# A change to a kernel

A Trainium2 kernel in raw Bass. Each change is traced through the code before it is run; then its result is given, and at the end why.

## The inputs

From the reference program:

~~~python
kernel_name = 'mk_prb_d2_jaxref_r8_95a273'
~~~

The reference program's inputs, by name, type and shape:

~~~text
L0_attn_x: float32 [2, 1024, 256]
L0_attn_W_rvk: float32 [768, 256]
L0_attn_W_out: float32 [256, 256]
L0_attn_time_decay: float32 [256]
L0_attn_time_first: float32 [256]
L0_ffn_Wr: float32 [256, 4]
L0_ffn_br: float32 [4]
L0_ffn_Wg: float32 [4, 256, 1024]
L0_ffn_Wu: float32 [4, 256, 1024]
L0_ffn_Wd: float32 [4, 1024, 256]
L1_attn_block_values: float32 [128, 64, 64, 16]
L1_attn_cols: int32 [128]
L1_attn_rows: int32 [128]
L1_ffn_weight: float32 [256, 256]
L1_ffn_rram_variation: float32 [256, 256]
~~~

## The kernel

This version passes the check below. Parts that the changes do not touch are left out, as marked.

~~~python
from contextlib import ExitStack
import numpy as np
import concourse.bass as bass
from concourse import mybir
F32 = mybir.dt.float32
I32 = mybir.dt.int32
F32R = mybir.dt.float32r
ALU = mybir.AluOpType
ACT = mybir.ActivationFunctionType
AX = mybir.AxisListType
ds = bass.ds
P = 128
BATCH, SEQ, C = 2, 1024, 256
NT = BATCH * SEQ // P
KC = C // P
NE, FF = 4, 1024
# ... lines 17 to 22 stand in the diff
NROW = SEQ // BS
TAPS = KS // 2
# ... lines 25 to 27 left out
SUPERS = 4
MACROS = 2 * SUPERS
BW = KS * BS // 2
MW = 2 * BW
TRASH = MACROS * TAPS * 2
RING = 4
TH_X, TH_W, SC_W = 0.33, 0.2, 0.6
EPS = 1e-5
UNIT = 12
EXPS = 6
STATE = 5
RP = 6
def col_of(i):
    b, half, m = i // 8, (i % 8) // 4, i % 4
    return (2 * half + b) * QT + m * P
# ... lines 43 to 50 stand in the diff
            place[name] = -(-nc.sbuf_base // 32) * 32
            return ctx.enter_context(nc.sbuf_tensor(name, shape, dt))
        def over(name, base, first_col, cols_):
            return nc.alloc_sbuf_tensor_at(name, [P, cols_], F32R, offset=place[base] + 4 * first_col)[:, :]
        def bank(name):
            return ctx.enter_context(nc.psum_tensor(name, [P, 512], F32))
        def sem(name):
            return ctx.enter_context(nc.semaphore(name))
        per_e = 3 * KC * FF
        per_r = 3 * KC * QT
        assert 2 * per_r == per_e and ROUNDS == 4
        big = sb("big", [P, NE * per_e + per_r + STATE * (QT + 1) + 2 * QT])
        up_at, down_at = KC * FF, 2 * KC * FF
        kvr_loop = big[:, (NE - 1) * per_e:NE * per_e + per_r].rearrange("p (j c a t) -> p j c a t",
                                                                       j=ROUNDS - 1, c=KC, a=3)
        kvr0 = sb("kvr0", [P, 1, KC, 3, QT])
        at = 0
        def part(cols_):
            nonlocal at
            at += cols_
# ... lines 71 to 83 stand in the diff
        w2 = [w.rearrange("p (h j m) -> p h j m", h=2, j=TAPS)
              for w in (kvr0[:, :, :, :, :].rearrange("p a c q t -> p (a c q t)")[:, 0:2 * MW],
                        ring[:, :, :].rearrange("p n w -> p (n w)"), acc[:, 0:2 * MW], acc[:, 2 * MW:4 * MW])]
        xd = part(BATCH * (NROW // 2) * 3 * HW).rearrange("p (b i q k) -> p b i q k", b=BATCH, i=NROW // 2, q=3)
        w_sum = part((SUPERS - 1) * MW).rearrange("p (s j m) -> p s j m", s=SUPERS - 1, j=TAPS)
        spare = part(MW).rearrange("p (h j o) -> p h j o", h=2, j=TAPS)
        halved = part(2 * MW).rearrange("p (h j q o) -> p h j q o", h=2, j=TAPS, q=2)
        wk = big[:, NE * per_e:]
# ... lines 92 to 95 left out
        x1 = wk[:, 0:NT * C].rearrange("p (i c) -> p i c", i=NT)
        x1_rows = x1.rearrange("p (b r) c -> p b r c", b=BATCH)
        o1 = NT * C
        wout_sb = wk[:, o1:o1 + KC * C].rearrange("p (k c) -> p k c", k=KC)
        wt_sb = wk[:, o1 + 512:o1 + 1024].rearrange("p (k c) -> p k c", k=KC)
        rr_sb = wk[:, o1 + 1024:o1 + 1536].rearrange("p (k c) -> p k c", k=KC)
        h = sb("h", [P, FF])
# ... lines 103 to 111 stand in the diff
        br_sb = sb("br_sb", [P, NE])
        dec = sb("dec", [P, KC])
        wv = sb("wv", [P, KC])
        uv = sb("uv", [P, KC])
        carry = sb("carry", [P, KC, ROUNDS + 2, STATE])
        hs = sb("hs", [P, 2, KC])
        cab = sb("cab", [P, 2, KC])
# ... lines 119 to 125 stand in the diff
        not_before = th[:, 0, 2 * P:3 * P]
        new_token = th[:, 0, 384:448]
        new_expert = th[:, 0, 448:512]
        starts = sb("starts", [P, NT])
        tiles = sb("tiles", [P, LOADS])
        rows_i = sb("rows_i", [P, NBLK], I32)
        cols_i = sb("cols_i", [P, NBLK], I32)
        rc_i = sb("rc_i", [P, 2], I32)
        slot_i = sb("slot_i", [P, NBLK], I32)
        spill = sb("spill", [P, NBLK])
        lower = sb("lower", [P, 1])
        rp_i = sb("rp_i", [P, 2], I32)
        cp_i = sb("cp_i", [P, NBLK], I32)
        own_half = sb("own_half", [P, NBLK])
        srow_i = sb("srow_i", [P, MACROS], I32)
        scol_i = sb("scol_i", [P, MACROS], I32)
# ... lines 142 to 147 stand in the diff
        mv = sb("mv", [P, NT, 2])
        ve = sb("ve", [P, NT])
# ... lines 150 to 152 left out
        nmr = sb("nmr", [P, NT])
        xq = yg
        xqt_r = over("xqt_r", "tr", 0, NT * C).rearrange("p (k n) -> p k n", k=KC)
        wt_hi = over("wt_hi", "big", NE * per_e + o1 + 512, KC * C).rearrange("p (k c) -> p k c", k=KC)
        wt_lo = over("wt_lo", "th", 512, KC * C).rearrange("p (k c) -> p k c", k=KC)
        e2 = 2 * per_e
        x_hi = over("x_hi", "tr", 0, NT * P * KC).rearrange("p (k n) -> p k n", k=KC)
        x_lo = over("x_lo", "big", e2, NT * P * KC).rearrange("p (k n) -> p k n", k=KC)
        w_hi = over("w_hi", "big", e2 + NT * P * KC, KC * 3 * C).rearrange("p (k c) -> p k c", k=KC)
        w_lo = over("w_lo", "big", w_at, KC * 3 * C).rearrange("p (k c) -> p k c", k=KC)
        wr_2 = over("wr_2", "big", e2 + NT * P * KC + KC * 3 * C, KC * 2 * NE).rearrange("p (k e) -> p k e", k=KC)
        assert NT * P * KC + KC * 3 * C + KC * 2 * NE <= per_e
# ... lines 165 to 180 left out
        odd = key
        same = b2[:, 256:384]
        tmp = b2[:, 384:512]
# ... lines 184 to 193 left out
        py = bank("py")
# ... lines 195 to 205 left out
        s_zf = sem("s_zf")
        s_we = [sem(f"s_we{n}") for n in range(NE)]
        s_wt = sem("s_wt")
        s_k = sem("s_k")
# ... lines 210 to 230 left out
        s_gt = sem("s_gt")
        s_cv = sem("s_cv")
        s_sc = sem("s_sc")
        s_bk = [sem(f"s_bk{n}") for n in range(RING)]
        s_ba = sem("s_ba")
        s_xs = sem("s_xs")
# ... lines 237 to 241 left out
        s_h = sem("s_h")
        s_tr = sem("s_tr")
# ... lines 244 to 249 stand in the diff
        s_wk = sem("s_wk")
        s_ex = sem("s_ex")
        s_cu = sem("s_cu")
        s_hs = sem("s_hs")
        s_cab = sem("s_cab")
        s_l1 = sem("s_l1")
        s_gy = [sem(f"s_gy{n}") for n in range(4)]
# ... lines 257 to 280 left out
        s_ws = [sem(f"s_ws{n}") for n in range(SUPERS)]
        s_sp = sem("s_sp")
# ... lines 283 to 296 stand in the diff
            count = [0]
            def step(eng, ins):
                ins.then_inc(s, 1)
                count[0] += 1
                eng.wait_ge(s, count[0])
            return step
        E3_TILE = 9
        ROUND_TILES = 4
        LOOP = 2
        TAIL = LOOP + ROUND_TILES * (ROUNDS - 1)
        MAYBE = MT - 2
        def rest(eng, tile_, finish):
            used = eng.value_load(used_i[0:1, 0:1], min_val=NT, max_val=MT)
            def from_(s):
                if s == MT:
# ... lines 312 to 318 left out
        def skip_counts(eng, pairs_):
            for s_, now, _ in pairs_:
                eng.wait_ge(s_, now)
            for s_, _, more in pairs_:
                eng.sem_inc(s_, more)
        @block.sync
        def _(sp):
            def load_x(n):
                sp.dma_start(x_in[:, 4 * n:4 * n + 4, :], x_v[:, 4 * n:4 * n + 4, :]).then_inc(s_x[n], 16)
# ... lines 328 to 335 left out
            sp.dma_start(uv[:, :], first).then_inc(s_c, 16)
            sp.dma_start(rows_i[:, :], rows.partition_broadcast(P)).then_inc(s_c, 16)
# ... lines 338 to 348 stand in the diff
                from_ = (w_g, w_u, w_d)[part_][e]
                sp.dma_start(to.rearrange("p (k f) -> p k f", k=KF if part_ == 2 else KC),
                             from_.rearrange("(k p) f -> p k f", p=P)).then_inc(s_we[e], 16)
            def load_chunk(e, part_, q):
                w = big[:, e * per_e:(e + 1) * per_e]
                if part_ == 2:
                    to = w[:, down_at + q * 2 * C:down_at + (q + 1) * 2 * C].rearrange("p (k c) -> p k c", k=2)
                    from_ = w_d[e, q * 2 * P:(q + 1) * 2 * P, :].rearrange("(k p) c -> p k c", p=P)
                else:
                    k, at_ = q // 2, q % 2 * (FF // 2)
                    to = w[:, (up_at if part_ else 0) + k * FF + at_:][:, 0:FF // 2]
                    from_ = (w_u if part_ else w_g)[e, k * P:(k + 1) * P, at_:at_ + FF // 2]
                sp.dma_start(to, from_).then_inc(s_we[e], 16)
# ... lines 362 to 364 left out
            for n in range(RING):
                sp.dma_start(ring[:, n, :], blocks[n]).then_inc(s_bk[n], 16)
            sp.wait_ge(s_xo, NT)
            for q in range(3):
# ... lines 369 to 374 stand in the diff
                one = blocks[n:n + 1] if isinstance(n, int) else blocks[ds(n, 1)]
                sp.dma_start(ring[:, slot, :], one.rearrange("a p w -> p (a w)")).then_inc(s_bk[slot], 16)
            def refills_with(e, first_turn):
                for m in range(CHUNKS):
                    refill(RING * first_turn + m, m % RING)
                    load_chunk(e, m // 4, m % 4)
            def refills(a_, b_):
                with sp.Fori(a_, b_) as i:
                    for n in range(RING):
                        refill(RING * i + n, n)
            expert_here(0)
            refills(1, 2)
            sp.wait_ge(s_rv, RP * ROUNDS)
            refills_with(1, 2)
            refills(5, 6)
            expert_here(1)
            refills_with(2, 6)
            refills(9, 10)
            expert_here(2)
# ... lines 394 to 419 stand in the diff
                                     acc_slots[64 * half:64 * half + 64, 2 * s + col, :]).then_inc(s_ws[s], 16)
            sp.wait_ge(s_cv, 1)
            many = sp.value_load(pairs_i[0:1, 0:1], min_val=0, max_val=NBLK)
            with sp.If(many > SUPERS):
                sp.wait_ge(s_y, MT)
                with sp.Fori(0, NBLK) as n:
                    sp.wait_ge(s_sp, n + 1)
                    for col in range(2):
                        sp.dma_start(spare[64 * col:64 * col + 64, :, :, :].rearrange("p h j o -> p h (j o)"),
                                     blocks[ds(n, 1)].rearrange("a (h p) w -> (a p) h w", h=2)).then_inc(s_sd2, 16)
            for n in range(NT // 2):
                sp.wait_ge(s_fa, 2 * n + 2)
                sp.dma_start(out_v[:, 2 * n:2 * n + 2, :], x1[:, 2 * n:2 * n + 2, :]).then_inc(s_o, 16)
            sp.wait_ge(s_o, 16 * (NT // 2))
# ... lines 434 to 440 stand in the diff
            step(g, g.memset(lower[0:64, :], 0.0))
            step(g, g.memset(lower[64:128, :], 1.0))
            step(g, g.affine_select(out=ident[:, :], in_=ident[:, :], compare_op=ALU.not_equal, fill=1.0,
                                    base=0, pattern=[[-1, P]], channel_multiplier=1))
            step(g, g.affine_select(out=before[:, :], in_=ones[:, :], compare_op=ALU.is_gt, fill=0.0,
                                    base=0, pattern=[[1, P]], channel_multiplier=-1))
            step(g, g.affine_select(out=after, in_=ones[:, :], compare_op=ALU.is_gt, fill=0.0,
                                    base=0, pattern=[[-1, P]], channel_multiplier=1))
            step(g, g.iota(iota, pattern=[[1, P]], base=0, channel_multiplier=0,
                           allow_small_or_imprecise_dtypes=True))
            step(g, g.iota(iota_r, pattern=[[-1, P]], base=P, channel_multiplier=0,
                           allow_small_or_imprecise_dtypes=True))
            step(g, g.iota(starts[:, :], pattern=[[P, NT]], base=0, channel_multiplier=0,
                           allow_small_or_imprecise_dtypes=True))
            step(g, g.iota(tiles[:, :], pattern=[[1, LOADS]], base=0, channel_multiplier=0,
                           allow_small_or_imprecise_dtypes=True))
            step(g, g.memset(not_before, -1.0))
            step(g, g.affine_select(out=not_before, in_=not_before, compare_op=ALU.is_ge, fill=0.0,
                                    base=0, pattern=[[-1, P]], channel_multiplier=1))
            step(g, g.memset(th[:, 0, 384:512], 1.0))
# ... lines 461 to 466 stand in the diff
            g.wait_ge(s_wr, 16)
# ... lines 468 to 476 left out
            g.wait_ge(s_zf, 32)
            for i in range(NT):
                g.indirect_dma_start(out=slots_x, out_offset=bass.IndirectOffsetOnAxis(ap=pos_i[:, i:i + 1], axis=0),
                                     in_=xn[:, i, :], in_offset=None).then_inc(s_sc, 16)
            g.wait_ge(s_cv, 1)
            g.wait_ge(s_az, 1)
            def add_block(n, place, turn, first_add=False):
                slot = g.value_load(slot_i[0:1, ds(n, 1)], min_val=0, max_val=TRASH)
                g.wait_ge(s_bk[place], 16 * turn)
                if not first_add:
                    g.wait_ge(s_ba, n)
                a = acc_runs[:, ds(slot, TAPS, 2), :]
                g.tensor_tensor(a, a, ring[:, place, :].rearrange("p (j o) -> p j o", j=TAPS), ALU.add)\
# ... lines 490 to 508 stand in the diff
                a.wait_ge(s_tp, n + 1)
# ... lines 510 to 512 left out
            def deviation(m):
                a.wait_ge(s_ve, m + 1)
                a.activation(ve[:, 4 * m:4 * m + 4], mv[:, 4 * m:4 * m + 4, 1], ACT.Sqrt, bias=eps[:, 0:1])\
                    .then_inc(s_sd, 1)
# ... lines 517 to 525 stand in the diff
            a.wait_ge(s_rw, 16)
            a.activation(wr_2[:, :, 0:NE], wr_sb[:, :, :], ACT.Copy).then_inc(s_wh, 1)
# ... lines 528 to 543 left out
            def piece(j, p, src):
                c, kind = p // 3, p % 3
                a.wait_ge(s_rv, RP * j + p + 1)
                dst = (kvr_loop[:, j - 1] if j else kvr0[:, 0])[:, c, kind, :]
                if kind == 2:
                    a.activation(dst, src[:, :], ACT.Tanh, scale=0.5).then_inc(s_re, 1)
                else:
                    a.activation(dst, src[:, :], ACT.Copy).then_inc(s_re, 1)
            def exps(n, c):
                a.wait_ge(s_wk, UNIT * n + 3)
# ... lines 554 to 559 left out
                a.activation(gain, b2, ACT.Exp, scale=-1.0, bias=hs[:, 1, c:c + 1]).then_inc(s_ex, 1)
            def scaled(n, c):
                a.wait_ge(s_wk, UNIT * n + 6)
# ... lines 563 to 568 stand in the diff
                    .then_inc(s_xe, 1)
                load_slot_tile(s + 1)
# ... lines 571 to 577 left out
            def y_out(s, par, reuse):
                a.wait_ge(s_y, s + 1)
                a.wait_ge(s_ys[par], reuse + 16)
                a.activation(y_sb[:, par, :], py[:, 0:C], ACT.Copy).then_inc(s_ye, 1)
                a.wait_ge(s_ye, s + 1)
                a.dma_start(slots_y[ds(s * P, P), :], y_sb[:, par, :]).then_inc(s_ys[par], 16)
            def tile(s, par, unit=None, first_tile=False, stored=None, late=None):
                tanh(s, 0)
                if late:
                    scaled(*late)
                if not first_tile:
                    half_t(s - 1, 1)
                slot_tile_out(s + 1, 1 - par)
                tanh(s, 1)
                if unit:
                    exps(*unit)
                if not first_tile:
                    y_out(s - 1, 1 - par, stored)
                half_t(s, 0)
            for n in range(2):
                a.sem_inc(s_ys[n], 16)
            for q in range(RP * ROUNDS):
                if q == SOFTMAX_AT:
                    a.wait_ge(s_sub, 1)
                    a.activation(ex, lg, ACT.Exp).then_inc(s_el, 1)
                if q == EXPS_AT:
# ... lines 604 to 614 stand in the diff
                with a.Fori(0, ROUNDS - 1) as it:
                    for jj in range(ROUND_TILES):
                        u = (it * 2 + (2 + jj // 2), jj // 2)
                        tile(it * ROUND_TILES + (LOOP + jj), (LOOP + jj) % 2,
                             unit(u) if jj % 2 == 0 else None, late=unit(u) if jj % 2 else None,
                             stored=(it * 2 + (LOOP + jj - 1) // 2) * 16)
                for s in range(TAIL, MAYBE):
                    tile(s, s % 2, stored=(s - 1) // 2 * 16)
            a.wait_ge(s_zf, 32)
            a.wait_ge(s_pos, 1)
            e9 = a.value_load(eid_i[0:1, E3_TILE:E3_TILE + 1], min_val=0, max_val=NE - 1)
            with a.If(e9 > NE - 2):
                exps(1, 1)
                scaled(1, 1)
                with a.Fori(1, ROUNDS) as j:
                    for c in range(KC):
                        exps(j * 2 + c, c)
                        scaled(j * 2 + c, c)
                all_tiles(lambda u: None)
            with a.If(e9 < NE - 1):
# ... lines 635 to 641 stand in the diff
                                    (s_ye, s + 1, m)])
                    for q in range(s + 1, MT):
                        a.sem_inc(s_ys[q % 2], 16)
            rest(a, lambda s: tile(s, s % 2, stored=(s - 1) // 2 * 16), finish)
            a.activation(ve[:, 0:1], ve[:, 0:1], ACT.Sqrt).then_inc(s_q0, 1)
            def root(m):
                a.wait_ge(s_v1, m + 1)
                a.activation(ve[:, 4 * m:4 * m + 4], mv[:, 4 * m:4 * m + 4, 1], ACT.Sqrt, bias=eps[:, 0:1])\
                    .then_inc(s_q1, 1)
            for m in range(4):
                root(m)
                a.wait_ge(s_nm, m + 1)
                for i in (4 * m + 2, 4 * m + 3):
                    a.activation(xc[:, i // 8, i % 8, KS - 1:KS - 1 + C], x1[:, i, :], ACT.Identity,
                                 bias=nmr[:, i:i + 1], scale=rstd[:, i:i + 1]).then_inc(s_lo, 1)
# ... lines 657 to 661 left out
            for i in range(NT):
                a.wait_ge(s_qt, i + 1)
                a.activation(xqt_r[:, :, col_of(i):col_of(i) + P],
# ... lines 665 to 671 stand in the diff
            stay_warm(WARM_UP)
            def turn_pair(n):
# ... lines 674 to 677 left out
                for tt in range(2):
                    for k in range(KC):
                        q = (tt * KC + k) * P
                        mm = t.transpose(turned[n % 3][:, q:q + P], xn[:, 2 * n + tt, k * P:(k + 1) * P], ident[:, :])
                mm.then_inc(s_tp, 1)
            def piece(j, p, dst):
# ... lines 684 to 686 left out
                for n, (w, src, k) in enumerate(parts):
# ... lines 688 to 699 left out
            def pieces(q0, q1):
                for q in range(q0, q1):
                    if q >= 5:
                        t.wait_ge(s_re, q - 4)
# ... lines 704 to 733 left out
            t.wait_ge(s_k, N_CONST)
# ... lines 735 to 740 left out
            t.matmul(py[:, 256:384], first_b, before[:, :], start=True, stop=True).then_inc(s_gp, 1)
# ... lines 742 to 746 left out
            t.matmul(py[:, 416:417], first_b, ones[:, 0:1], start=True, stop=True).then_inc(s_gt, 1)
# ... lines 748 to 763 left out
            def turn_slots(s, py_free=None):
                t.wait_ge(s_xs, 16 * (s + 1))
                if py_free is not None:
                    t.wait_ge(s_ye, py_free)
# ... lines 768 to 770 left out
            def down(s, after_turn=0):
                e = t.value_load(eid_i[0:1, ds(s, 1)], min_val=0, max_val=NE - 1)
                t.wait_ge(s_ht, 2 * s + 2)
                t.wait_ge(s_ye, s)
                t.wait_ge(s_xe, s + 2 + after_turn)
                for k in range(KF):
                    mm = t.matmul(py[:, 0:C], h_t[:, k, :], big[:, ds(e * per_e + (down_at + k * C), C)],
                                  start=(k == 0), stop=(k == KF - 1))
                mm.then_inc(s_y, 1)
            def tile(s, par, first_tile=False, py_free=None):
                e = t.value_load(eid_i[0:1, ds(s, 1)], min_val=0, max_val=NE - 1)
                t.wait_ge(s_wt, e + 1)
                t.wait_ge(s_xe, s + 1)
                if not first_tile:
                    t.wait_ge(s_h, 2 * s - 1)
                gate_up(s, par, 0, e)
# ... lines 787 to 793 stand in the diff
                    t.wait_ge(s_re, RP * ROUNDS)
                else:
                    down(s - 1, after_turn=1)
# ... lines 797 to 804 stand in the diff
                for jj in range(ROUND_TILES):
                    tile(it * ROUND_TILES + (LOOP + jj), (LOOP + jj) % 2, py_free=it * ROUND_TILES + (LOOP + jj - 1))
            for s in range(TAIL, MAYBE):
                tile(s, s % 2, py_free=s - 1)
            def attend_x(i):
                t.matmul(eight[i // 2][:, C * (i % 2):C * (i % 2) + C], ident[:, :], x1[:, i, :],
                         start=True, stop=False)
            def attend_t(i):
                for k in range(KC):
                    mm = t.matmul(eight[i // 2][:, C * (i % 2):C * (i % 2) + C], tr[:, k, col_of(i):col_of(i) + P], wout_sb[:, k, :],
# ... lines 815 to 819 left out
            def finish(s):
                t.wait_ge(s_l1, 16 * 7)
                t.wait_ge(s_wk, UNIT * 2 * ROUNDS)
# ... lines 823 to 836 left out
            for i in range(MID, NT):
                if i == 8:
                    t.wait_ge(s_ht, 2 * MT)
                if i == 12:
                    t.wait_ge(s_ye, MT)
                    t.wait_ge(s_xe, MT + 1)
                attend(i)
            def dense(i):
# ... lines 845 to 849 left out
                for n, (k, w) in enumerate(parts):
                    mm = t.matmul(dst, xqt_r[:, k, col_of(i):col_of(i) + P],
                                  w[:, k, :], start=(n == 0), stop=(n == 2 * KC - 1))
                mm.then_inc(s_f, 1)
            t.wait_ge(s_zz, 1)
            t.wait_ge(s_ba, NBLK)
            cols_of = [t.value_load(scol_i[0:1, s:s + 1], min_val=0, max_val=NROW // 2 - 1) for s in range(SUPERS)]
            def whole(b, s=0):
                for tap in range(KS):
                    mm = t.matmul(eight[0 if b == 0 else 7][:, 0:C], w2[s][:, tap % 2, tap // 2, :],
                                  xc[:, b, ds(cols_of[s], 1), tap:tap + C].rearrange("p a u -> p (a u)"),
                                  start=(tap == 0), stop=(tap == KS - 1))
                mm.then_inc(s_z1, 1)
            def half_length(out_, w, s, plane):
                for j in range(TAPS):
                    mm = t.matmul(out_, w[:, j, :],
                                  xd[:, :, ds(cols_of[s], 1), plane, j:j + HC].rearrange("p b a u -> p b (a u)"),
                                  start=(j == 0), stop=(j == TAPS - 1))
# ... lines 868 to 883 left out
            with t.If(many > SUPERS):
                t.wait_ge(s_za, 2 * SUPERS)
# ... lines 886 to 897 left out
            t.wait_ge(s_za, 2 + 2 * (SUPERS - 2))
# ... lines 899 to 909 left out
        def _(v):
# ... lines 911 to 947 left out
            v.wait_ge(s_k, N_CONST)
            v.wait_ge(s_c, 16 * N_SMALL)
            v.wait_ge(s_lg, ROUNDS)
# ... lines 951 to 957 left out
            v.scalar_tensor_tensor(out=oh.rearrange(flat), in0=hits, scalar=1.0, in1=oh.rearrange(flat),
                                   op0=ALU.is_equal, op1=ALU.mult).then_inc(s_oh, 1)
            v.tensor_tensor(lg, lg, mx.unsqueeze(2).to_broadcast([P, NT, NE]), ALU.subtract).then_inc(s_sub, 1)
# ... lines 961 to 972 left out
            v.tensor_copy(pos_i[:, :], pos).then_inc(s_pi, 1)
# ... lines 974 to 989 left out
            step(v, v.scalar_tensor_tensor(out=tmp, in0=cp_i[:, :], scalar=-2.0, in1=cols_i[:, :],
                                           op0=ALU.mult, op1=ALU.add))
            step(v, v.tensor_scalar(own_half[:, :], tmp, lower[:, 0:1], None, ALU.is_equal))
            step(v, v.scalar_tensor_tensor(out=spill[:, :], in0=tmp, scalar=float(2 * TAPS), in1=odd,
                                           op0=ALU.mult, op1=ALU.add))
            step(v, v.tensor_copy(rows_i[:, :], slot_i[:, :]))
            step(v, v.tensor_tensor(tmp, same, after, ALU.mult))
            step(v, v.tensor_reduce(seenc, tmp, AX.X, ALU.add))
            step(v, v.tensor_scalar(firstc, seenc, 0.0, None, ALU.is_equal))
            v.tensor_scalar(first_b, ones[:, :], firstc, None, ALU.mult).then_inc(s_fb, 1)
            step(v, v.tensor_tensor(tmp, same, iota_r, ALU.mult))
            step(v, v.tensor_reduce(fidx, tmp, AX.X, ALU.max))
            step(v, v.tensor_scalar(fidx, fidx, -1.0, float(P), ALU.mult, ALU.add))
            step(v, v.tensor_scalar(same, iota, fidx, None, ALU.is_equal))
            v.wait_ge(s_gp, 1)
            step(v, v.tensor_tensor(tmp, same, py[:, 256:384], ALU.mult))
            step(v, v.tensor_reduce(gid, tmp, AX.X, ALU.add))
            step(v, v.tensor_scalar(gid_d, ident[:, :], gid, None, ALU.mult))
# ... lines 1008 to 1023 stand in the diff
            step(v, v.memset(carry[:, :, :, 0:1], -1e38))
            step(v, v.memset(carry[:, :, :, 1:STATE], 0.0))
            v.wait_ge(s_cu, 1)
            step(v, v.tensor_scalar(wv[:, :], wv[:, :], -1.0, None, ALU.mult))
            step(v, v.tensor_tensor(hs[:, 0, :], wv[:, :], uv[:, :], ALU.add))
# ... lines 1029 to 1034 stand in the diff
                kk, vv, tt = (kvr[:, ds(jr, 1), c, q, :].rearrange("p a t -> p (a t)") for q in range(3))
                o_old, o_new = opq[:, 0, 0:QT], opq[:, 0, 1:QT + 1]
# ... lines 1037 to 1039 left out
                w_b = wv[:, c:c + 1].to_broadcast([P, QT])
# ... lines 1041 to 1044 left out
                pieces = RP * j + 3 * c
                steps = [
                    lambda: v.tensor_copy(opq[:, :, 0:1], carry[:, c, ds(j, 1), :].rearrange("p a q -> p q a")),
                    lambda: scan(o_new, w_b, kk, opq[:, 0, 0:1], ALU.add, ALU.max),
                    lambda: stt(out=b1, in0=o_old, scalar=wv[:, c:c + 1], in1=kk, op0=ALU.add, op1=ALU.subtract),
                    lambda: tt_(add_new, up_new, vv, ALU.mult),
                    lambda: scan(qs_new, up_old, fade, opq[:, 2, 0:1], ALU.add, ALU.mult),
# ... lines 1052 to 1061 left out
                waits = {1: [(s_re, pieces + 1)],
# ... lines 1063 to 1068 left out
                for q in range(*part_):
                    for s_, val in waits.get(q, []):
                        v.wait_ge(s_, val)
                    v.wait_ge(s_wk, UNIT * n + q)
                    steps[q]().then_inc(s_wk, 1)
            def act_half(s, f):
                v.wait_ge(s_th, 2 * s + f + 1)
                v.scalar_tensor_tensor(out=th[:, f, :], in0=th[:, f, :], scalar=1.0, in1=pu[f][:, :],
                                       op0=ALU.add, op1=ALU.mult).then_inc(s_ha, 1)
                v.wait_ge(s_ha, 2 * s + f + 1)
                v.scalar_tensor_tensor(out=h[:, 512 * f:512 * f + 512], in0=pg[f][:, :], scalar=0.5,
                                       in1=th[:, f, :], op0=ALU.mult, op1=ALU.mult).then_inc(s_h, 1)
            def tile(s, unit=None, part_a=None, part_b=None, j_static=False):
                act_half(s, 0)
                if unit:
                    wkv(*unit, part_a, j_static)
                act_half(s, 1)
                if unit:
                    wkv(*unit, part_b, j_static)
            PARTS = [((0, 3), (3, 6)), ((6, 9), (9, UNIT))]
            wkv(0, 0, 0, (0, UNIT), j_static=True)
            def all_tiles(unit):
                for s in range(LOOP):
                    tile(s, unit((1, 0, 1)), *PARTS[s], j_static=True)
                with v.Fori(0, ROUNDS - 1) as it:
                    for jj in range(ROUND_TILES):
                        tile(it * ROUND_TILES + (LOOP + jj), unit((it * 2 + (2 + jj // 2), it + 1, jj // 2)), *PARTS[jj % 2])
                for s in range(TAIL, MAYBE):
                    tile(s)
            e9 = v.value_load(eid_i[0:1, E3_TILE:E3_TILE + 1], min_val=0, max_val=NE - 1)
            with v.If(e9 > NE - 2):
                wkv(1, 0, 1, (0, UNIT), j_static=True)
                with v.Fori(1, ROUNDS) as j:
                    for c in range(KC):
                        wkv(j * 2 + c, j, c, (0, UNIT))
# ... lines 1104 to 1106 left out
            def finish(s):
                m = MT - 1 - s
# ... lines 1109 to 1112 left out
            v.wait_ge(s_l1, 16 * 7)
            pos_w, neg_w = th[:, 0, :].rearrange("p (k c) -> p k c", k=KC), th[:, 1, :].rearrange("p (k c) -> p k c", k=KC)
            step(v, v.tensor_scalar(pos_w, wt_sb, TH_W, SC_W, ALU.is_gt, ALU.mult))
            step(v, v.tensor_scalar(neg_w, wt_sb, -TH_W, -SC_W, ALU.is_lt, ALU.mult))
            step(v, v.tensor_tensor(pos_w, pos_w, neg_w, ALU.add))
            step(v, v.tensor_tensor(pos_w, pos_w, rr_sb, ALU.add))
# ... lines 1119 to 1122 left out
            def weight_sum(s):
                v.wait_ge(s_ws[s], 64)
                v.tensor_tensor(w_sum[:, s - 1], w2[s][:, 0, :, :], w2[s][:, 1, :, :], ALU.add).then_inc(s_wsum, 1)
# ... lines 1126 to 1132 stand in the diff
                    v.scalar_tensor_tensor(out=x1[:, i, :], in0=yg[:, i, :], scalar=top_w[:, i:i + 1],
                                           in1=eight[i // 2][:, C * (i % 2):C * (i % 2) + C],
                                           op0=ALU.mult, op1=ALU.add).then_inc(s_a1, 1)
                v.wait_ge(s_a1, 4 * m + 4)
                for i in own:
                    ins = v.bn_stats(stats[:, i, :], x1[:, i, :])
# ... lines 1139 to 1143 left out
            def normalise(m):
# ... lines 1145 to 1147 left out
                v.scalar_tensor_tensor(out=nmr[:, own], in0=mv[:, own, 0], scalar=-1.0, in1=rstd[:, own],
# ... lines 1149 to 1173 left out
            def whole_sum(b):
# ... lines 1175 to 1178 left out
                v.tensor_tensor(rows_, rows_, eight[0 if b == 0 else 7][:, 0:C], ALU.add).then_inc(s_za, 1)
# ... lines 1180 to 1199 left out
            v.wait_ge(s_za, 2 * SUPERS)
            many = v.value_load(pairs_i[0:1, 0:1], min_val=0, max_val=NBLK)
            with v.If(many > SUPERS):
# ... lines 1203 to 1215 left out
                v.wait_ge(s_sv, NBLK + 1)
            for i in range(NT):
                v.wait_ge(s_f, i + 1)
                v.tensor_tensor(x1[:, i, :], x1[:, i, :], four[2 + i % 2][:, 0:C], ALU.add).then_inc(s_fa, 1)
# ... lines 1220 to 1251 left out
~~~

## The check

Each version is built for the chip and then run in the instruction-level simulator with its race detector on. The run must end, and the outputs must be finite and agree with the reference within bounds. A version can fail by a data race, a semaphore race, a deadlock, NaN or inf, wrong values, a read of memory that it has not written, or a refusal by the build. The simulator fills memory that was never written with NaN and refuses most reads of bytes that still belong to an earlier tile. The race detector takes semaphore waits and drains, with what follows from them, as order. Queue order serves between TensorE's matmuls and transposes, except in the row-tile case below; on another engine it does not order a compute instruction's write after an earlier compute instruction's read, whatever the distance. It also counts as data races, when nothing orders them, two engines on one PSUM bank and 32-partition quadrant, reads included; two matmuls from different row tiles of one tiling mode into one bank and quadrant; and two Pool instructions in which different Q7 cores both read or both write the same 16 partitions, the cores being counted from each operand's start partition. A wait on an engine's compute instruction covers its earlier compute instructions. Most reads of SBUF or PSUM bytes last written under another tensor's name are refused, padding included.

## Change 1, to the kernel above

~~~diff
--- before.py
+++ after.py
@@ -17,6 +17,8 @@
 KF = FF // P
 MT = NT + NE - 1
 LOADS = MT + 2
+CX = C + 2
+LEAD, STAGED = 96, 12
 QT = 512
 ROUNDS = BATCH * SEQ // QT
 NBLK, BS, KS = 128, 64, 16
@@ -43,8 +45,9 @@
 def build(nc, x, w_rvk, w_out, decay, first, w_r, b_r, w_g, w_u, w_d, blocks, cols, rows, w_t, rram, out):
     x_v = x.rearrange("(i p) c -> p i c", p=P)
     out_v = out.rearrange("(i p) c -> p i c", p=P)
-    slots_x = nc.dram_tensor("slots_x", (LOADS * P, C), F32).ap()
+    slots_x = nc.dram_tensor("slots_x", (LOADS * P, CX), F32).ap()
     slots_y = nc.dram_tensor("slots_y", (MT * P, C), F32).ap()
+    rows_y = nc.dram_tensor("rows_y", ((NT + 2) * P, C), F32).ap()
     with ExitStack() as ctx:
         place = {}
         def sb(name, shape, dt=F32):
@@ -71,13 +74,14 @@
             assert at <= NE * per_e
             return big[:, at - cols_:at]
         xc = part(NT * XW).rearrange("p (b i u) -> p b i u", b=BATCH, i=NROW // 2)
+        staged = kvr0[:, :, :, :, :].rearrange("p a c q t -> p (a c q t)").rearrange("p (n c) -> p n c", n=STAGED)
         yg_at = at
         yg = part(NT * C).rearrange("p (i c) -> p i c", i=NT)
         tr = sb("tr", [P, KC, NT * P])
         acc_cols = MACROS * MW
         acc = sb("acc", [P, acc_cols + MW])
         x_in = big[:, 0:NT * C].rearrange("p (i c) -> p i c", i=NT)
-        xn = big[:, per_e:per_e + NT * C].rearrange("p (i c) -> p i c", i=NT)
+        xn = big[:, per_e:per_e + NT * CX].rearrange("p (i c) -> p i c", i=NT)
         acc_runs = acc[:, :].rearrange("p (g o) -> p g o", o=BS)
         acc_slots = acc[:, 0:acc_cols].rearrange("p (g w) -> p g w", g=MACROS)
         ring = sb("ring", [P, RING, BW])
@@ -103,9 +107,9 @@
         th = sb("th", [P, 2, 512])
         h_t = sb("h_t", [P, KF, P])
         y_sb = sb("y_sb", [P, 2, C])
-        xs = sb("xs", [P, C])
+        xs = sb("xs", [P, CX])
         xs_t = sb("xs_t", [P, 2, KC, P])
-        w_at = per_e + NT * C
+        w_at = per_e + NT * CX
         assert w_at + KC * 3 * C <= 2 * per_e
         wrvk_sb = big[:, w_at:w_at + KC * 3 * C].rearrange("p (k c) -> p k c", k=KC)
         wr_sb = sb("wr_sb", [P, KC, NE])
@@ -119,7 +123,7 @@
         ident = sb("ident", [P, P])
         before = th[:, 0, 0:P]
         after = h[:, 0:P]
-        zero = h[:, P:P + C]
+        fill = h[:, P:P + 2 * CX].rearrange("p (n c) -> p n c", n=2)
         iota = h_t[:, 0, :]
         iota_r = h_t[:, 1, :]
         ones = th[:, 0, P:2 * P]
@@ -142,6 +146,7 @@
         pairs_i = sb("pairs_i", [P, 1], I32)
         pos_i = sb("pos_i", [P, NT], I32)
         eid_i = sb("eid_i", [P, LOADS], I32)
+        ids = sb("ids", [P, 2 * LOADS], I32)
         used_i = sb("used_i", [P, 1], I32)
         top_w = sb("top_w", [P, NT])
         stats = sb("stats", [P, NT, 6])
@@ -244,6 +249,9 @@
         s_ht = sem("s_ht")
         s_y = sem("s_y")
         s_ye = sem("s_ye")
+        s_id = sem("s_id")
+        s_yt = sem("s_yt")
+        s_st = [sem(f"s_st{n}") for n in range(4)]
         s_ys = [sem("s_ys0"), sem("s_ys1")]
         s_rv = sem("s_rv")
         s_re = sem("s_re")
@@ -283,14 +291,13 @@
         s_sv = sem("s_sv")
         s_o = sem("s_o")
         block = ctx.enter_context(nc.Block())
-        N_CONST = 19
+        N_CONST = 21
         WARM_UP = 12
         E3_TURN = 22
         MID = 8
         CHUNKS = 12
         X_TURN = 29
         EXPS_AT = 19
-        SCALED_AT = EXPS_AT + 3
         SOFTMAX_AT = 6
         N_SMALL = 7
         def stepper(s):
@@ -338,11 +345,11 @@
             sp.dma_start(cols_i[:, :], cols.partition_broadcast(P)).then_inc(s_c, 16)
             sp.dma_start(rc_i[:, 0:1], rows.unsqueeze(1)).then_inc(s_c, 16)
             sp.dma_start(rc_i[:, 1:2], cols.unsqueeze(1)).then_inc(s_c, 16)
-            sp.wait_ge(s_k, 1)
-            sp.dma_start(slots_x.rearrange("(i p) c -> p i c", p=P),
-                         zero.unsqueeze(1).to_broadcast([P, LOADS, C])).then_inc(s_zf, 16)
-            sp.dma_start(slots_y[MAYBE * P:MT * P, :].rearrange("(i p) c -> p i c", p=P),
-                         zero.unsqueeze(1).to_broadcast([P, MT - MAYBE, C])).then_inc(s_zf, 16)
+            sp.wait_ge(s_k, 2)
+            slots_in = slots_x.rearrange("(i p) c -> p i c", p=P)
+            for n in range(2):
+                sp.dma_start(slots_in[:, n::2, :], fill[:, n:n + 1, :].to_broadcast([P, (LOADS + 1 - n) // 2, CX]))\
+                    .then_inc(s_zf, 16)
             def load_part(e, part_):
                 w = big[:, e * per_e:(e + 1) * per_e]
                 to = (w[:, 0:up_at], w[:, up_at:down_at], w[:, down_at:])[part_]
@@ -369,6 +376,7 @@
                 load_part(0, q)
             sp.wait_ge(s_sc, 16 * NT)
             sp.dma_start(xs[:, :], slots_x[0:P, :]).then_inc(s_xs, 16)
+            sp.dma_start(ids[:, 0:2], slots_x[0:P, C:CX].bitcast(I32)).then_inc(s_id, 16)
             full = NBLK // RING
             def refill(n, slot):
                 sp.wait_ge(s_ba, n - RING + 1)
@@ -394,26 +402,40 @@
             refills(10, E3_TURN)
             sp.wait_ge(s_wk, UNIT * KC * (ROUNDS - 1))
             refills_with(NE - 1, E3_TURN)
-            refills(E3_TURN + 3, E3_TURN + 4)
             expert_here(NE - 1)
-            refills(E3_TURN + 4, X_TURN)
-            sp.wait_ge(s_wk, UNIT * 2 * ROUNDS)
-            for q in range(4):
-                refill(RING * X_TURN + q, q)
-                sp.dma_start(x1[:, 4 * q:4 * q + 4, :], x_v[:, 4 * q:4 * q + 4, :]).then_inc(s_l1, 16)
-            for q, (to, from_) in enumerate(((wout_sb, w_out), (wt_sb, w_t), (rr_sb, rram))):
-                refill(RING * X_TURN + RING + q, q)
-                sp.dma_start(to, from_.rearrange("(k p) c -> p k c", p=P)).then_inc(s_l1, 16)
-            refill(RING * X_TURN + RING + 3, 3)
-            refills(X_TURN + 2, full)
-            for n in range(full * RING, NBLK):
+            def stage(k):
+                sp.wait_ge(s_ys[k % 2], 16 * (k // 2 + 2))
+                if k >= STAGED:
+                    sp.wait_ge(s_yt, 16 * (k - STAGED + 1))
+                sp.dma_start(staged[:, k % STAGED, :], slots_y[k * P:(k + 1) * P, :]).then_inc(s_st[k % 4], 16)
+            late = [(x1[:, 4 * q:4 * q + 4, :], x_v[:, 4 * q:4 * q + 4, :]) for q in range(4)]
+            late += [(to, from_.rearrange("(k p) c -> p k c", p=P))
+                     for to, from_ in ((wout_sb, w_out), (wt_sb, w_t), (rr_sb, rram))]
+            for n in range(LEAD + RING, NBLK):
+                if n % 2 == 0:
+                    stage((n - LEAD - RING) // 2)
                 refill(n, n % RING)
+                q = n - RING * X_TURN
+                if q == 0:
+                    sp.wait_ge(s_wk, UNIT * 2 * ROUNDS)
+                if 0 <= q < len(late):
+                    sp.dma_start(*late[q]).then_inc(s_l1, 16)
+            for k in range(NT - 2, NT):
+                stage(k)
+            sp.wait_ge(s_yt, 16 * NT)
             sp.wait_ge(s_ba, NBLK)
             for s in range(SUPERS):
                 if s == 2:
                     for n in range(2):
                         sp.wait_ge(s_ws[n], 64)
-                    sp.wait_ge(s_gy[3], 64)
+                    sp.wait_ge(s_yt, 16 * MT)
+                    for m in range(4):
+                        sp.dma_start(yg[:, 4 * m:4 * m + 4, :],
+                                     rows_y[4 * m * P:4 * (m + 1) * P, :].rearrange("(i p) c -> p i c", p=P))\
+                            .then_inc(s_gy[m], 16)
+                    for n in range(2):
+                        sp.wait_ge(s_ys[n], 16 * ((MT + 1 - n) // 2 + 1))
+                    sp.wait_ge(s_gy[3], 16)
                 for half in range(2):
                     for col in range(2):
                         sp.dma_start(w2[s][64 * col:64 * col + 64, half, :, :].rearrange("p j m -> p (j m)"),
@@ -434,7 +456,8 @@
         @block.gpsimd
         def _(g):
             step = stepper(s_k)
-            step(g, g.memset(zero, 0.0))
+            step(g, g.memset(fill[:, :, 0:C], 0.0))
+            step(g, g.iota(fill[:, :, C:CX].bitcast(I32), pattern=[[P, 2], [0, 2]], base=NT * P, channel_multiplier=1))
             step(g, g.memset(eps[:, :], EPS))
             step(g, g.memset(ones[:, :], 1.0))
             step(g, g.memset(ident[:, :], 0.0))
@@ -461,6 +484,7 @@
             step(g, g.memset(new_token.rearrange("p (i e) -> p i e", e=NE)[:, :, 0:1], 0.0))
             step(g, g.memset(new_expert.rearrange("p (e i) -> p e i", e=NE)[:, :, 0:1], 0.0))
             step(g, g.memset(t_e[:, 0:1], 0.0))
+            step(g, g.iota(xn[:, :, C:CX].bitcast(I32), pattern=[[P, NT], [0, 2]], base=0, channel_multiplier=1))
             g.wait_ge(s_wh, 1)
             g.tensor_tensor(wr_2[:, :, NE:], wr_sb[:, :, :], wr_2[:, :, 0:NE].bitcast(F32), ALU.subtract)\
                 .then_inc(s_wl, 1)
@@ -490,19 +514,30 @@
                     .then_inc(s_ba, 1)
             for n in range(RING):
                 add_block(n, n, 1, first_add=n == 0)
-            with g.Fori(1, NBLK // RING) as i:
+            with g.Fori(1, LEAD // RING) as i:
                 for n in range(RING):
                     add_block(RING * i + n, n, i + 1)
-            for n in range(NBLK // RING * RING, NBLK):
-                add_block(n, n % RING, n // RING + 1)
+            def to_rows(s):
+                return bass.IndirectOffsetOnAxis(ap=ids[:, 2 * s:2 * s + 1], axis=0)
+            def store_rows(s):
+                g.wait_ge(s_id, 16 * (s + 1))
+                g.wait_ge(s_st[s % 4], 16 * (s // 4 + 1))
+                g.indirect_dma_start(out=rows_y, out_offset=to_rows(s), in_=staged[:, s % STAGED, :],
+                                     in_offset=None).then_inc(s_yt, 16)
+            def store_drained_rows(s):
+                g.wait_ge(s_id, 16 * (s + 1))
+                g.wait_ge(s_ye, s + 1)
+                g.indirect_dma_start(out=rows_y, out_offset=to_rows(s), in_=y_sb[:, s % 2, :],
+                                     in_offset=None).then_inc(s_yt, 16)
+            assert NBLK - LEAD == 2 * NT
+            for s in range(NT):
+                store_rows(s)
+                for n in range(LEAD + 2 * s, LEAD + 2 * s + 2):
+                    add_block(n, n % RING, n // RING + 1)
+            for s in range(NT, MT):
+                store_drained_rows(s)
             g.wait_ge(s_y, MT)
             g.memset(xc[:, :, :, 0:KS - 1], 0.0).then_inc(s_zz, 1)
-            for n in range(2):
-                g.wait_ge(s_ys[n], 16 * ((MT + 1 - n) // 2 + 1))
-            for i in range(NT):
-                g.indirect_dma_start(out=yg[:, i, :], out_offset=None, in_=slots_y,
-                                     in_offset=bass.IndirectOffsetOnAxis(ap=pos_i[:, i:i + 1], axis=0))\
-                    .then_inc(s_gy[i // 4], 16)
         @block.scalar
         def _(a):
             def high(n):
@@ -517,9 +552,9 @@
             def normal(m):
                 a.wait_ge(s_rs, m + 1)
                 for i in range(4 * m, 4 * m + 4):
-                    a.activation(xn[:, i, :], x_in[:, i, :], ACT.Identity, bias=nmr[:, i:i + 1],
+                    a.activation(xn[:, i, 0:C], x_in[:, i, :], ACT.Identity, bias=nmr[:, i:i + 1],
                                  scale=rstd[:, i:i + 1]).then_inc(s_xo, 1)
-            a.wait_ge(s_k, 2)
+            a.wait_ge(s_k, 3)
             a.activation(root0[:, :], eps[:, :], ACT.Sqrt).then_inc(s_q2, 1)
             deviation(0)
             normal(0)
@@ -563,6 +598,8 @@
                 a.activation(fade, opq[:, 3, 1:QT + 1], ACT.Copy, scale=cab[:, 1, c:c + 1]).then_inc(s_ex, 1)
             def load_slot_tile(s):
                 a.dma_start(xs[:, :], slots_x[ds(s * P, P), :]).then_inc(s_xs, 16)
+                a.wait_ge(s_id, s * 16)
+                a.dma_start(ids[:, ds(s * 2, 2)], slots_x[ds(s * P, P), C:CX].bitcast(I32)).then_inc(s_id, 16)
             def slot_tile_out(s, par):
                 a.wait_ge(s_xt, s + 1)
                 a.activation(xs_t[:, par, :, :], py[:, C:C + KC * P].rearrange("p (k n) -> p k n", k=KC), ACT.Copy)\
@@ -604,11 +641,10 @@
                     a.wait_ge(s_hs, 2)
                     a.activation(cab[:, :, :], hs[:, :, :], ACT.Exp).then_inc(s_cab, 1)
                     exps(0, 0)
-                if q == SCALED_AT:
-                    a.wait_ge(s_cab, 1)
-                    scaled(0, 0)
                 piece(q // RP, q % RP, ring_banks[q % 5])
             slot_tile_out(0, 0)
+            a.wait_ge(s_cab, 1)
+            scaled(0, 0)
             def all_tiles(unit):
                 tile(0, 0, unit((1, 1)), first_tile=True)
                 tile(1, 1, late=unit((1, 1)), stored=0)
@@ -635,7 +671,11 @@
                 all_tiles(lambda u: u)
             def finish(s):
                 half_t(s, 1)
+                if s >= NT + 2:
+                    a.wait_ge(s_yt, 16 * (s - 1))
                 y_out(s, s % 2, s // 2 * 16)
+                a.wait_ge(s_xs, 16 * (s + 3))
+                a.wait_ge(s_id, 16 * (s + 3))
                 m = MT - 1 - s
                 if m:
                     skip_counts(a, [(s_th, 2 * s + 2, 2 * m), (s_xe, s + 2, m), (s_ht, 2 * s + 2, 2 * m),
@@ -665,7 +705,7 @@
                              four[i % 2][:, 0:KC * P].rearrange("p (k n) -> p k n", k=KC), ACT.Copy).then_inc(s_qe, 1)
         @block.tensor
         def _(t):
-            t.wait_ge(s_k, 7)
+            t.wait_ge(s_k, 8)
             def stay_warm(n):
                 for _ in range(n):
                     t.matmul(pr[:, 0:P], ident[:, :], ident[:, :], start=True, stop=True)
@@ -787,7 +827,9 @@
                 if not first_tile:
                     turn_h(s - 1, 1)
                 turn_slots(s + 1, py_free)
-                if not first_tile:
+                if first_tile:
+                    t.wait_ge(s_re, RP * ROUNDS - 1)
+                else:
                     t.wait_ge(s_h, 2 * s)
                 gate_up(s, par, 1, e)
                 if first_tile:
@@ -797,8 +839,8 @@
                 turn_h(s, 0, first_half=first_tile)
             t.wait_ge(s_pos, 1)
             t.wait_ge(s_cv, 1)
-            t.wait_ge(s_re, RP * ROUNDS)
             turn_slots(0)
+            t.wait_ge(s_re, RP * ROUNDS - 3)
             tile(0, 0, first_tile=True)
             tile(1, 1)
             with t.Fori(0, ROUNDS - 1) as it:
@@ -1008,16 +1050,6 @@
             step(v, v.tensor_scalar(row_b, ones[:, :], rowf, None, ALU.mult))
             step(v, v.tensor_scalar(col_b, ones[:, :], colf, None, ALU.mult))
             v.tensor_scalar(sel, iota[:, 0:MACROS], gid, firstc, ALU.is_equal, ALU.mult).then_inc(s_gd, 1)
-            v.wait_ge(s_gt, 1)
-            step(v, v.scalar_tensor_tensor(out=tmp, in0=py[:, 256:384], scalar=float(4 * TAPS), in1=spill[:, :],
-                                           op0=ALU.mult, op1=ALU.add))
-            step(v, v.tensor_scalar(slot_i[:, :], tmp, float(TRASH), None, ALU.min))
-            step(v, v.tensor_scalar(tmp, odd, lower[:, 0:1], None, ALU.is_equal))
-            step(v, v.scalar_tensor_tensor(out=spill[:, :], in0=py[:, 256:384], scalar=float(SUPERS), in1=tmp,
-                                           op0=ALU.is_ge, op1=ALU.mult))
-            step(v, v.tensor_copy(srow_i[:, :], py[:, 384:384 + MACROS]))
-            step(v, v.tensor_copy(scol_i[:, :], py[:, 400:400 + MACROS]))
-            v.tensor_copy(pairs_i[:, :], py[:, 416:417]).then_inc(s_cv, 1)
             v.wait_ge(s_el, 1)
             step(v, v.tensor_reduce(sums, ex, AX.X, ALU.add))
             step(v, v.reciprocal(top_w[:, :], sums))
@@ -1029,6 +1061,16 @@
             v.tensor_scalar(hs[:, 1, :], hs[:, 0, :], 0.0, None, ALU.min).then_inc(s_hs, 1)
             v.wait_ge(s_hs, 1)
             v.tensor_scalar(hs[:, 0, :], hs[:, 0, :], -1.0, 0.0, ALU.mult, ALU.min).then_inc(s_hs, 1)
+            v.wait_ge(s_gt, 1)
+            step(v, v.scalar_tensor_tensor(out=tmp, in0=py[:, 256:384], scalar=float(4 * TAPS), in1=spill[:, :],
+                                           op0=ALU.mult, op1=ALU.add))
+            step(v, v.tensor_scalar(slot_i[:, :], tmp, float(TRASH), None, ALU.min))
+            step(v, v.tensor_scalar(tmp, odd, lower[:, 0:1], None, ALU.is_equal))
+            step(v, v.scalar_tensor_tensor(out=spill[:, :], in0=py[:, 256:384], scalar=float(SUPERS), in1=tmp,
+                                           op0=ALU.is_ge, op1=ALU.mult))
+            step(v, v.tensor_copy(srow_i[:, :], py[:, 384:384 + MACROS]))
+            step(v, v.tensor_copy(scol_i[:, :], py[:, 400:400 + MACROS]))
+            v.tensor_copy(pairs_i[:, :], py[:, 416:417]).then_inc(s_cv, 1)
             def wkv(n, j, c, part_, j_static=False):
                 kvr = kvr0 if j_static else kvr_loop
                 jr = 0 if j_static else j - 1
@@ -1126,7 +1168,7 @@
             v.wait_ge(s_y, MT)
             weight_sum(1)
             def sums_of(m):
-                v.wait_ge(s_gy[m], 64)
+                v.wait_ge(s_gy[m], 16)
                 v.wait_ge(s_at, 4 * m + 4)
                 own = range(4 * m, 4 * m + 4)
                 for i in own:
~~~

### Trace

1. Hunks in order.
   - Constants `CX`, `LEAD=96`, `STAGED=12` are added. `slots_x` gets 258 columns, and `rows_y` is new in DRAM.
   - `staged` aliases `kvr0`. `xn`, `xs` and `w_at` use `CX`, and `fill` replaces `zero` in `h`.
   - `ids` is new, with semaphores `s_id`, `s_yt`, `s_st[4]`. `N_CONST` becomes 21 and `SCALED_AT` goes.
   - SP: fill DMAs, the first `ids` load, `stage(k)`, late loads, `rows_y` to `yg`.
   - Pool: two iotas, `store_rows`, `store_drained_rows`; the gather is removed.
   - ACT: `ids` loads, `scaled(0, 0)` moved, waits in `finish`. PE: `s_k` and `s_re` thresholds. DVE: the `s_cv` block moved, `s_gy` threshold 16.

2. Constant counts. Pool steps are now fill memset 1, fill iota 2, eps 3, ones 4, ident 5, lower 6 and 7, ident select 8. The waits `s_k` 2 (SP), 3 (ACT) and 8 (PE) match these, and the two added iotas turn 19 into 21.

3. Space. `xn` takes 16*258 = 4128 columns, so `w_at` = 6144+4128 = 10272, and adding 1536 gives 11808, below 12288. `fill` takes `h[:, 128:644]` of 1024. `staged` needs 12*256 = 3072 columns, which equals 2*3*512 in `kvr0`. The fill DMAs cover 11 even and 10 odd tiles of `LOADS` = 21. All of this fits.

4. Who writes the ids? Scatters of `xn[:, i, :]` carry token number 128*i+p, written by the Pool iota behind a `step` wait. Unused slots keep (16+n)*128+p from the fill, and `s_zf` 32 precedes the scatters. Rows reach 18*128-1, inside `rows_y`. ACT writes only `xn[:, i, 0:C]`, so it leaves the id columns intact.

5. Can `ids` counts hang? Load 0 on SP brings `s_id` to 16; load s waits `s * 16`, so one is in flight. Tile s loads s+2, so after tile s the total is 16*(s+3). Tiles through 16 always run, so the total is at least 304, what `store_drained_rows(18)` needs. `finish(16)` leaves exactly 304.

6. Is `kvr0` free when `stage(0)` writes it? SP has passed `s_wk` >= 72, which is units 0 to 5, while `kvr0` serves units 0 and 1. That closes the reuse. `stage(0)` waits `s_ys[0]` >= 32, which is the initial 16 plus the store of tile 0.

7. Refill progress. `refills_with(3, 22)` ends at block 99. SP then issues stage(0) and refill(100), which needs `s_ba` 97, add_block(96), behind store_rows(0), behind stage(0). A middle trip, k=5 at n=110, follows refill(109), needing `s_ba` 106. The last trip is n=126 with stage(13), then stages 14 and 15. There is no cycle here: stage 12 waits `s_yt` 16, and store 0 was issued long before.

8. Can stage DMAs share `s_st` badly? Stage(k+4) at n=108+2k follows refill(107+2k), which needs add_block(103+2k), issued after store_rows(k+3) and so after the wait for stage k. One DMA per semaphore is in flight. That one closes.

9. Does the same hold for `s_yt`? Every store does `.then_inc(s_yt, 16)`, and Pool never waits on `s_yt`. Between two stores stand only waits on `s_ba`, `s_bk`, `s_id` and `s_st`, and from store 16 on also on `s_ye`. Stores 0, 1, 2 and on can thus be in flight together. At stage(12) SP runs `sp.wait_ge(s_yt, 16 * (k - STAGED + 1))`, that is 16. By then, n=124, refill(123) has needed `s_ba` >= 120, so stores 0 to 11 are issued; add_block(119) follows store 11. The 16 can come from store 5 alone, or from pieces of several. The Trainium skill's DMA page says two DMAs in flight on one semaphore let the wait pass before the intended one has landed, and that two DMAs on one queue are not ordered. The guarded bytes are `staged[:, 0, :]`, which store 0 may still be reading. Stages 13 to 15 (32, 48, 64) repeat it.

10. Does another line force store 0 to finish? Stage k needs `s_ys`, `s_yt` and, through refills, `s_ba`. None of these derives from store 0's completion. The suspicion stands.

11. Other partial waits. SP `s_yt` 16*NT = 256 comes before `w2[0]` overwrites `kvr0`; stores 16 and 17 may already be issued and can supply part. `finish(18)` waits 272 before rewriting `y_sb[:, 0, :]`, while store 17 may also be in flight, so store 16 is not singled out. Only 16*MT = 304 is a full total.

12. Padding rows: two experts' last tiles of equal parity both scatter to rows (16+n)*128+p for high p, with no wait between them. That is a second possible write overlap in `rows_y`, depending on the routing, and only in rows nobody reads.

13. Moved DVE block: its `s_gt` wait is kept, and `s_cv` still precedes `wkv(0, ...)`. `scaled(0, 0)` now follows `slot_tile_out(0, 0)`, which needs turn_slots(0), which needs `s_cv`; DVE posts that before unit 0. No cycle shows. The lowered `s_re` thresholds depend on bank assignments in left-out lines.

14. `yg` is loaded after `s_yt` 304, which implies `s_ye` 19, so all down products are done. Each `s_gy[m]` has one DMA and the wait is 16. Rows 0 to 2047 are each written by one real token.

15. Weighing: deadlock, space and unwritten reads close. The partial waits on `s_yt`, met first at stage(12), can be satisfied by increments of unordered DMAs. That is a semaphore race on every schedule the detector considers, with a data race on `staged` behind it; the padding overlap ranks second. The forecast is a semaphore race, with some doubt over whether the checker orders completions on the Pool DMA queue.

Verdict before the run: it fails with a semaphore race (chance of passing: 30 in 100).

### Result

The version failed with a data race.

~~~text
RaceCondition: Single-core race (core 0)
WRITE(rows_y) without proper synchronization with prior op WRITE(rows_y) that updates s_yt to 80, but this WRITE only waited on s_yt >= 0. Both are SDMA packets (numbered per (queue, engine) ring, over the whole run, in the order their producers registered them): prior is packet #20 on SWDGE queue 0 (qPoolDynamic) engine 6; current is packet #22 on SWDGE queue 0 (qPoolDynamic) engine 6: same ring (engine 6), but no packet from #20 up to (not including) #22 carries DMB or WB, and a bit on the later packet itself orders nothing before it. Remedy: DMB or WB on the earlier packet (or one between t [cut]
Prior Instruction I-926 :  PL DMACopy out=[dt.float32@rows_y_set:[[256, 2304], [1, 256]]] in=[dt.float32@kvr0_set+1024:[[3072, 128], [1, 256]], dt.int32@ids_set+8:[[42, 128], [1, 1]], R[Pool_last_index_924]] queue=qPoolDynamic mode=Copy oob_is_err=True cce_op=AluOpType.bypass single_packet=False ant_dge_precooked=False  update:S[s_yt]+=16
Current Instruction I-1008 :  PL DMACopy out=[dt.float32@rows_y_set:[[256, 2304], [1, 256]]] in=[dt.float32@kvr0_set+1536:[[3072, 128], [1, 256]], dt.int32@ids_set+12:[[42, 128], [1, 1]], R[Pool_last_index_1006]] queue=qPoolDynamic mode=Copy oob_is_err=True cce_op=AluOpType.bypass single_packet=False ant_dge_precooked=False  update:S[s_yt]+=16
~~~

## Trying a fix

Step 12's padding overlap. The prior DMACopy (kvr0_set+1024, ids_set+8, s_yt to 80) is store_rows(4); the current one (+1536, +12) is store_rows(6), equal parity, waiting for s_yt 0. Waiting for every earlier store also cures steps 9 and 11. The unguarded s_ys increments in `finish` are the same slip.

~~~diff
--- before.py
+++ after.py
@@ -521,4 +521,5 @@
                 return bass.IndirectOffsetOnAxis(ap=ids[:, 2 * s:2 * s + 1], axis=0)
             def store_rows(s):
+                g.wait_ge(s_yt, 16 * s)
                 g.wait_ge(s_id, 16 * (s + 1))
                 g.wait_ge(s_st[s % 4], 16 * (s // 4 + 1))
@@ -526,4 +527,5 @@
                                      in_offset=None).then_inc(s_yt, 16)
             def store_drained_rows(s):
+                g.wait_ge(s_yt, 16 * s)
                 g.wait_ge(s_id, 16 * (s + 1))
                 g.wait_ge(s_ye, s + 1)
@@ -682,4 +684,5 @@
                                     (s_ye, s + 1, m)])
                     for q in range(s + 1, MT):
+                        a.wait_ge(s_ys[q % 2], 16 * (q // 2 + 1))
                         a.sem_inc(s_ys[q % 2], 16)
             rest(a, lambda s: tile(s, s % 2, stored=(s - 1) // 2 * 16), finish)
~~~

Store s now starts at s_yt 16*s, the full total of its predecessors, so padding writes are ordered and the waits for 16 to 64, 256 and 272 become exact. The s_ys waits reach 144 and 160, totals that stores already issued supply. No wait needs a later store, so no cycle appears. The remaining risk is a hidden second fault, chiefly in the lowered s_re thresholds or the moved block, which rest partly on left-out lines. Chance of passing: 76 in 100.

The patched version passed the check.

The run confirms that the patched version passes, in the simulator and not on a chip. The waits on `s_yt` cure the overlap and add more order than it needs: stores of opposite parity no longer overlap, though that order also makes the single `s_yt` exact. Splitting `s_yt` by parity, with matching waits in the stores, in `stage`, in `finish` and before SP's later loads, would let stores of opposite parity run together. The guard on `s_ys` was not tested alone, so it is not proven.

## Why change 1 failed

A completion wait orders the writes of two DMAs; their place in one queue or ring does not. That is the rule of the Trainium skill's DMA page, and the message applies it to one ring. Before the change no two of these transfers shared a target: ACT stored each tile to its own rows of `slots_y`, and Pool gathered into separate `yg[:, i, :]`.

On a chip the reported pair does no harm by the code: `yg` reads only rows 0 to 2047, so whichever padding write lands last is never seen (not run).

The trace in hindsight. Step 12 described the reported overlap but called it dependent on routing, and step 15 ranked it below the partial waits. Assumed unchecked was that padding tiles of equal parity might not occur. Nineteen tiles hold 19*128 - 2048 = 384 padding rows, at most 128 a tile, so at least three tiles have padding and two share a parity. If each expert fills its tiles from row 0, which is likely, both pad p = 127.

Order was missed too. By step 9's own count stores 0 to 11 are issued before `stage(12)`, so tiles 4 and 6 meet first. The semaphore race that step 15 forecast was not reported. Its hazard, an intermediate `s_yt` total that does not name store 0, is supported by the DMA page, but no run showed it. By the same page, step 9 goes too far in saying that store 5 alone can supply the 16: all 16 engines post an increment for each Pool DMA, and an engine's increment lands only after its earlier writes, its increment for store 0 included. Pieces of several stores, from engines that have run ahead, can still supply it.

In the patched version store s waits for all s earlier stores, so its increment is ordered after those that any smaller total counts. The waits in `stage` and `finish` then name their stores exactly. The counts in steps 5, 7 and 8 hold.

To carry over. When a gather becomes a scatter with dummy rows for padding, list which DMAs share a dummy row and look for a completion wait between them, even if nobody reads it. Count the padding before calling the overlap data-dependent, and place it in time against the other suspicions.
